# Two-layer transformer: gated head mixing, top-2 experts, then sixteen-head attention

A Trainium2 kernel in Tile, and a series of changes to it. Each change is traced through the code, then its result is given.

For each of 16 batches, the generator `before_attention` runs layer 0 (layernorm, per-head gated weights, a shared expert and 16 gated experts) and ends with the normalised, transposed tokens `x1T`. `attention(b)` then runs layer 1 over eight head pairs, and its `fill()` calls advance `before_attention(b + 1)` one yield at a time, so the two batches interleave. TensorE writes into eight PSUM banks (`ps_mm` 2, `ps_s` 3, `ps_t` 2, `ps_o` 1), VectorE and ScalarE evacuate them, and GpSimd does elementwise work in SBUF. Semaphores come from tracked reads and writes of tiles. A tile whose tag has no free slot waits until an earlier tile of that tag has had its last access.

## The inputs

The reference program's inputs, by name, type and shape:

~~~text
L0_attn_hidden_states: float32 [16, 512, 256]
L0_attn_qkv_w: float32 [768, 256]
L0_attn_q_norm_w: float32 [256]
L0_attn_k_norm_w: float32 [256]
L0_attn_lr_proj_w: float32 [12, 256]
L0_attn_lr_proj_b: float32 [12]
L0_attn_w0: float32 [4, 128, 64]
L0_attn_w1: float32 [4, 64, 128]
L0_attn_w2: float32 [4, 128, 64]
L0_ffn_centroids: float32 [16, 256]
L0_ffn_expert_biases: float32 [16]
L0_ffn_Wr: float32 [16, 256, 256]
L0_ffn_br: float32 [16, 256]
L0_ffn_Ws: float32 [2, 256, 256]
L0_ffn_bs: float32 [2, 256]
L1_attn_gamma: float32 [256]
L1_attn_w_qkv: float32 [256, 3072]
L1_attn_w_out: float32 [1024, 256]
L1_ffn_weight: float32 [256, 256]
L1_ffn_alpha: float32 [1]
L1_ffn_bias: float32 [256]
~~~

## The kernel

This version passes the check below.

~~~python
import math
from contextlib import ExitStack
import concourse.bass as bass
import concourse.tile as tile
from concourse import mybir
from concourse.bass import ts
from concourse.masks import make_identity
from concourse._compat import with_exitstack
F32 = mybir.dt.float32
AF = mybir.ActivationFunctionType
ALU = mybir.AluOpType
AX = mybir.AxisListType
PSUM = bass.MemoryType.PSUM
P = 128
B, S, D = 16, 512, 256
NT = S // P
ND = D // P
NH0, DH0 = 4, 64
HID = 128
NE = 16
NEP = NE // 2
H1, DH1 = 16, 64
NP1 = H1 // 2
INNER = H1 * DH1
@with_exitstack
def two_layer_kernel(
    ctx: ExitStack,
    tc: tile.TileContext,
    x: bass.AP,
    wq0: bass.AP,
    qnw: bass.AP,
    w0: bass.AP,
    w1: bass.AP,
    w2: bass.AP,
    cent: bass.AP,
    ebias: bass.AP,
    wr: bass.AP,
    br: bass.AP,
    ws: bass.AP,
    bs: bass.AP,
    gamma: bass.AP,
    wqkv: bass.AP,
    wout: bass.AP,
    wf: bass.AP,
    alpha: bass.AP,
    fbias: bass.AP,
    out: bass.AP,
):
    nc = tc.nc
    const = ctx.enter_context(tc.tile_pool(name="const", bufs=1))
    act = ctx.enter_context(tc.tile_pool(name="act", bufs=1))
    small = ctx.enter_context(tc.tile_pool(name="small", bufs=2))
    att = ctx.enter_context(tc.tile_pool(name="att", bufs=2))
    ps_mm = ctx.enter_context(tc.tile_pool(name="ps_mm", bufs=2, space=PSUM))
    ps_s = ctx.enter_context(tc.tile_pool(name="ps_s", bufs=3, space=PSUM))
    ps_t = ctx.enter_context(tc.tile_pool(name="ps_t", bufs=2, space=PSUM))
    ps_o = ctx.enter_context(tc.tile_pool(name="ps_o", bufs=1, space=PSUM))
    def mm_bank(name):
        return ps_mm.tile([P, 512], F32, tag="mm", name=name)
    def load_x(b):
        t = act.tile([P, NT, D], F32, tag="x", name=f"x_{b}")
        nc.sync.dma_start(out=t, in_=x[b].rearrange("(p t) d -> p t d", t=NT))
        return t
    xs = {0: load_x(0)}
    def const_tile(shape, name):
        return const.tile(shape, F32, tag=name, name=name)
    wq0_sb = const_tile([P, ND, D], "wq0_sb")
    nc.scalar.dma_start(out=wq0_sb, in_=wq0.rearrange("(c p) o -> p c o", p=P))
    cent_sb = const_tile([P, ND, NE], "cent_sb")
    nc.scalar.dma_start(out=cent_sb, in_=cent)
    ebias_sb = const_tile([P, NE], "ebias_sb")
    nc.scalar.dma_start(out=ebias_sb, in_=ebias.partition_broadcast(P))
    qnw_sb = const_tile([P, D], "qnw_sb")
    nc.scalar.dma_start(out=qnw_sb, in_=qnw.partition_broadcast(P))
    w0_sb = const_tile([P, NH0 // 2, HID], "w0_sb")
    nc.sync.dma_start(out=w0_sb, in_=w0.rearrange("j p f -> p j f"))
    w2_sb = const_tile([P, NH0 // 2, HID], "w2_sb")
    nc.sync.dma_start(out=w2_sb, in_=w2.rearrange("j p f -> p j f"))
    w1_sb = const_tile([P, NH0, DH0], "w1_sb")
    nc.sync.dma_start(out=w1_sb, in_=w1)
    br_sb = const_tile([NE, D], "br_sb")
    nc.sync.dma_start(out=br_sb, in_=br)
    ws_raw = act.tile([P, 2, ND, D], F32, tag="hid", name="ws_raw")
    nc.sync.dma_start(out=ws_raw, in_=ws)
    bs_raw = act.tile([P, 2 * D], F32, tag="sig", name="bs_raw")
    nc.sync.dma_start(out=bs_raw, in_=bs.partition_broadcast(P))
    wr_sb = const_tile([P, ND, NE * D], "wr_sb")
    for c in range(ND):
        nc.scalar.dma_start(out=wr_sb[:, c], in_=wr[:, c])
    gamma_sb = const_tile([P, ND], "gamma_sb")
    nc.sync.dma_start(out=gamma_sb, in_=gamma)
    alpha_sb = const_tile([P, 1], "alpha_sb")
    nc.sync.dma_start(out=alpha_sb, in_=alpha.partition_broadcast(P))
    fbias_sb = const_tile([P, D], "fbias_sb")
    nc.sync.dma_start(out=fbias_sb, in_=fbias.partition_broadcast(P))
    wqkv_sb = const_tile([P, ND, 3 * INNER], "wqkv_sb")
    for c in range(ND):
        nc.sync.dma_start(out=wqkv_sb[:, c], in_=wqkv[ts(c, P), :])
    wout_sb = const_tile([P, NP1, D], "wout_sb")
    nc.scalar.dma_start(out=wout_sb, in_=wout.rearrange("(k p) o -> p k o", p=P))
    ident = const_tile([P, P], "ident")
    make_identity(nc, ident)
    eps5 = const_tile([P, 1], "eps5")
    nc.gpsimd.memset(eps5, 1e-5)
    eps6 = const_tile([P, 1], "eps6")
    nc.gpsimd.memset(eps6, 1e-6)
    ones = const_tile([P, P], "ones")
    nc.gpsimd.memset(ones, 1.0)
    ws_sb = const_tile([P, ND, D], "ws_sb")
    bs_sb = const_tile([P, D], "bs_sb")
    nc.vector.tensor_tensor(ws_sb, ws_raw[:, 0], ws_raw[:, 1], ALU.add)
    nc.vector.tensor_scalar(ws_sb, ws_sb, 0.5, None, ALU.mult)
    nc.vector.tensor_tensor(bs_sb, bs_raw[:, :D], bs_raw[:, D:], ALU.add)
    nc.vector.tensor_scalar(bs_sb, bs_sb, 0.5, None, ALU.mult)
    wf_sb = const_tile([P, ND, D], "wf_sb")
    def prepare_layer1():
        g1 = const_tile([P, ND], "g1")
        nc.vector.tensor_scalar(g1, gamma_sb, 1.0, math.sqrt(D), ALU.add, ALU.mult)
        for c in range(ND):
            for j in range(3):
                w = wqkv_sb[:, c, ts(j, INNER)]
                nc.vector.tensor_scalar(
                    w, w, g1[:, c : c + 1], DH1**-0.5 if j == 0 else 1.0, ALU.mult, ALU.mult
                )
        w_raw = act.tile([P, ND, D], F32, tag="tmp", name="w_raw")
        nc.sync.dma_start(out=w_raw, in_=wf.rearrange("(c p) o -> p c o", p=P))
        asum = const_tile([P, 1], "asum")
        nc.scalar.activation(wf_sb, w_raw, AF.Abs, accum_out=asum)
        tot = mm_bank("tot")
        nc.tensor.matmul(tot[:, 0:1], ones, asum, start=True, stop=True)
        thr = const_tile([P, 2], "thr")
        inv = 1.0 / (D * D)
        nc.vector.tensor_scalar(thr[:, 0:1], tot[:, 0:1], inv, 0.7, ALU.mult, ALU.mult)
        nc.vector.tensor_scalar(thr[:, 1:2], thr[:, 0:1], -1.0, None, ALU.mult)
        nc.vector.tensor_scalar(wf_sb, w_raw, thr[:, 0:1], alpha_sb, ALU.is_gt, ALU.mult)
        nc.vector.tensor_scalar(w_raw, w_raw, thr[:, 1:2], alpha_sb, ALU.is_lt, ALU.mult)
        nc.vector.tensor_tensor(wf_sb, wf_sb, w_raw, ALU.subtract)
    junk = const_tile([P, D], "junk")
    def square_sums(dst, src):
        for t in range(NT):
            nc.scalar.activation(junk, src[:, t], AF.Square, accum_out=dst[:, t : t + 1])
    def layernorm(dst, src, name):
        mean = small.tile([P, NT], F32, tag="mean", name=f"mean_{name}")
        nc.vector.tensor_reduce(mean, src, AX.X, ALU.add)
        nc.vector.tensor_scalar(mean, mean, 1.0 / D, None, ALU.mult)
        for t in range(NT):
            nc.vector.tensor_scalar(
                dst[:, t], src[:, t], mean[:, t : t + 1], None, ALU.subtract
            )
        rstd = small.tile([P, NT], F32, tag="rstd", name=f"rstd_{name}")
        square_sums(rstd, dst)
        nc.scalar.activation(rstd, rstd, AF.Sqrt, bias=eps5, scale=1.0 / D)
        nc.vector.reciprocal(rstd, rstd)
        for t in range(NT):
            nc.vector.tensor_scalar(
                dst[:, t], dst[:, t], rstd[:, t : t + 1], None, ALU.mult
            )
    def transpose_tokens(dst, src, name):
        for c in range(ND):
            pt = mm_bank(f"tr_{name}_{c}")
            for t in range(NT):
                nc.tensor.transpose(pt[:, ts(t, P)], src[:, t, ts(c, P)], ident)
            nc.scalar.copy(dst[:, c], pt)
            yield
    def before_attention(b, ready):
        x_sb = xs.pop(b)
        xn = act.tile([P, NT, D], F32, tag="xn", name=f"xn_{b}")
        layernorm(xn, x_sb, f"a{b}")
        yield
        xnT = act.tile([P, ND, S], F32, tag="xnT", name=f"xnT_{b}")
        yield from transpose_tokens(xnT, xn, f"a{b}")
        acc = act.tile([P, NT, D], F32, tag="acc", name=f"acc_{b}", bufs=2)
        nc.gpsimd.tensor_tensor(acc, x_sb, xn, ALU.add)
        for t in range(NT):
            nc.gpsimd.tensor_tensor(acc[:, t], acc[:, t], bs_sb, ALU.add)
        if b + 1 < B:
            xs[b + 1] = load_x(b + 1)
        qw = act.tile([P, NT, D], F32, tag="qw", name=f"qw_{b}")
        ssq = small.tile([P, NT], F32, tag="ssq", name=f"ssq_{b}")
        for t2 in range(NT // 2):
            pq = mm_bank(f"pq_{b}_{t2}")
            for k in range(2):
                t = 2 * t2 + k
                for c in range(ND):
                    nc.tensor.matmul(
                        pq[:, ts(k, D)],
                        xnT[:, c, ts(t, P)],
                        wq0_sb[:, c],
                        start=(c == 0),
                        stop=(c == ND - 1),
                    )
                nc.scalar.activation(
                    junk, pq[:, ts(k, D)], AF.Square, accum_out=ssq[:, t : t + 1]
                )
                nc.vector.tensor_tensor(qw[:, t], pq[:, ts(k, D)], qnw_sb, ALU.mult)
            yield
        tmp = act.tile([P, NT, D], F32, tag="tmp", name=f"sq_{b}")
        nc.gpsimd.tensor_tensor(tmp, qw, qw, ALU.mult)
        hs = small.tile([P, NT, NH0], F32, tag="hs", name=f"hs_{b}")
        nc.vector.tensor_reduce(
            hs, tmp.rearrange("p t (h d) -> p t h d", d=DH0), AX.X, ALU.add
        )
        nc.vector.tensor_scalar(hs, hs, 2.0**-116, None, ALU.max)
        rq = small.tile([P, NT], F32, tag="rq", name=f"rq_{b}")
        nc.scalar.activation(rq, ssq, AF.Sqrt, bias=eps6, scale=1.0 / D)
        nc.scalar.activation(hs, hs, AF.Sqrt)
        nc.vector.reciprocal(rq, rq)
        rqb = rq.unsqueeze(2).to_broadcast([P, NT, NH0])
        fac = small.tile([P, NT, NH0], F32, tag="fac", name=f"fac_{b}")
        nc.vector.tensor_tensor(fac, hs, rqb, ALU.mult)
        nc.vector.tensor_scalar(fac, fac, 1e-5, None, ALU.add)
        nc.vector.reciprocal(fac, fac)
        nc.vector.tensor_tensor(fac, fac, rqb, ALU.mult)
        qv = qw.rearrange("p t (h d) -> p (t h) d", d=DH0)
        nc.gpsimd.tensor_tensor(
            qv,
            qv,
            fac.rearrange("p t h -> p (t h)").unsqueeze(2).to_broadcast([P, NT * NH0, DH0]),
            ALU.mult,
        )
        yield
        pr = mm_bank(f"pr_{b}")
        for t in range(NT):
            for c in range(ND):
                nc.tensor.matmul(
                    pr[:, ts(t, NE)],
                    xnT[:, c, ts(t, P)],
                    cent_sb[:, c],
                    start=(c == 0),
                    stop=(c == ND - 1),
                )
        lg = small.tile([P, NT, NE], F32, tag="lg", name=f"lg_{b}")
        nc.vector.tensor_tensor(
            lg,
            pr[:, : NT * NE].rearrange("p (t e) -> p t e", e=NE),
            ebias_sb.unsqueeze(1).to_broadcast([P, NT, NE]),
            ALU.add,
        )
        rmax = small.tile([P, NT], F32, tag="rmax", name=f"rmax_{b}")
        nc.vector.tensor_reduce(rmax, lg, AX.X, ALU.max)
        nc.vector.tensor_tensor(
            lg, lg, rmax.unsqueeze(2).to_broadcast([P, NT, NE]), ALU.subtract
        )
        nc.scalar.activation(lg, lg, AF.Exp)
        rsum = small.tile([P, NT], F32, tag="rsum", name=f"rsum_{b}")
        nc.vector.tensor_reduce(rsum, lg, AX.X, ALU.add)
        nc.vector.reciprocal(rsum, rsum)
        sm = small.tile([P, NT, NE + 8], F32, tag="sm", name=f"sm_{b}")
        nc.gpsimd.memset(sm[:, :, NE:], -1.0)
        nc.vector.tensor_tensor(
            sm[:, :, :NE], lg, rsum.unsqueeze(2).to_broadcast([P, NT, NE]), ALU.mult
        )
        yield
        top = small.tile([P, NT, 8], F32, tag="top", name=f"top_{b}")
        for t in range(NT):
            nc.vector.max(top[:, t], sm[:, t, :NE])
        nc.vector.memset(top[:, :, 2:], -1.0)
        rest = small.tile([P, NT, NE + 8], F32, tag="rest", name=f"rest_{b}")
        for t in range(NT):
            nc.vector.match_replace(rest[:, t], top[:, t], sm[:, t], 0.0)
        gate = small.tile([P, NT, NE], F32, tag="gate", name=f"gate_{b}")
        nc.vector.tensor_tensor(gate, sm[:, :, :NE], rest[:, :, :NE], ALU.subtract)
        yield
        qnT = act.tile([P, ND, S], F32, tag="qnT", name=f"qnT_{b}")
        yield from transpose_tokens(qnT, qw, f"q{b}")
        pg = mm_bank(f"pg_{b}")
        for t in range(NT):
            nc.tensor.transpose(pg[:NE, ts(t, P)], gate[:, t], ident)
        gateT = act.tile([NE, S], F32, tag="gateT", name=f"gateT_{b}")
        nc.scalar.copy(gateT, pg[:NE])
        yield
        hid = act.tile([P, NH0, S], F32, tag="hid", name=f"hid_{b}")
        for h in range(NH0):
            rows = slice((h % 2) * DH0, (h % 2 + 1) * DH0)
            p0 = mm_bank(f"p0_{b}_{h}")
            nc.tensor.matmul(p0, w0_sb[rows, h // 2], qnT[rows, h // 2], start=True, stop=True)
            p2 = mm_bank(f"p2_{b}_{h}")
            nc.tensor.matmul(p2, w2_sb[rows, h // 2], qnT[rows, h // 2], start=True, stop=True)
            sig = act.tile([P, S], F32, tag="sig", name=f"sig_{b}_{h}")
            nc.scalar.activation(sig, p0, AF.Sigmoid)
            nc.vector.tensor_tensor(hid[:, h], p0, sig, ALU.mult)
            nc.vector.tensor_tensor(hid[:, h], p2, hid[:, h], ALU.mult)
        yield
        for t in range(NT):
            tok = ts(t, P)
            po = mm_bank(f"po_{b}_{t}")[:, :D]
            nc.tensor.matmul(po, xnT[:, 0, tok], ws_sb[:, 0], start=True, stop=False)
            for h in range(NH0):
                nc.tensor.matmul(
                    po[:, ts(h, DH0)], hid[:, h, tok], w1_sb[:, h], start=False, stop=False
                )
            nc.tensor.matmul(po, gateT[:, tok], br_sb, start=False, stop=False)
            nc.tensor.matmul(po, xnT[:, 1, tok], ws_sb[:, 1], start=False, stop=True)
            nc.vector.tensor_tensor(acc[:, t], po, acc[:, t], ALU.add)
            yield
        for t in range(NT):
            for e2 in range(NEP):
                pe = mm_bank(f"pe_{b}_{t}_{e2}")
                for c in range(ND):
                    nc.tensor.matmul(
                        pe,
                        xnT[:, c, ts(t, P)],
                        wr_sb[:, c, ts(e2, 2 * D)],
                        start=(c == 0),
                        stop=(c == ND - 1),
                    )
                for k in range(2):
                    e = 2 * e2 + k
                    nc.vector.scalar_tensor_tensor(
                        acc[:, t],
                        pe[:, ts(k, D)],
                        gate[:, t, e : e + 1],
                        acc[:, t],
                        ALU.mult,
                        ALU.add,
                    )
                yield
        x1 = act.tile([P, NT, D], F32, tag="tmp", name=f"x1_{b}")
        layernorm(x1, acc, f"b{b}")
        nrm = small.tile([P, NT], F32, tag="nrm", name=f"nrm_{b}")
        square_sums(nrm, x1)
        nc.vector.tensor_scalar(nrm, nrm, 1e-24, None, ALU.max)
        nc.scalar.activation(nrm, nrm, AF.Sqrt)
        rnrm = small.tile([P, NT], F32, tag="rnrm", name=f"rnrm_{b}")
        nc.vector.reciprocal(rnrm, nrm)
        for t in range(NT):
            nc.vector.tensor_scalar(x1[:, t], x1[:, t], rnrm[:, t : t + 1], None, ALU.mult)
        yield
        x1T = act.tile([P, ND, S], F32, tag="x1T", name=f"x1T_{b}", bufs=2)
        ready[b] = (acc, nrm, x1T)
        yield from transpose_tokens(x1T, x1, f"b{b}")
    def attention(b, acc, nrm, x1T, fill):
        v = att.tile([P, NT, INNER], F32, tag="v", name=f"v_{b}", bufs=1)
        for t in range(NT):
            for n in range(INNER // 512):
                pv = mm_bank(f"pv_{b}_{t}_{n}")
                for c in range(ND):
                    nc.tensor.matmul(
                        pv,
                        x1T[:, c, ts(t, P)],
                        wqkv_sb[:, c, 2 * INNER + n * 512 : 2 * INNER + (n + 1) * 512],
                        start=(c == 0),
                        stop=(c == ND - 1),
                    )
                nc.scalar.copy(v[:, t, ts(n, 512)], pv)
        oT = att.tile([P, NP1, S], F32, tag="oT", name=f"oT_{b}", bufs=1)
        def project(p):
            qk = []
            for j in range(2):
                pp = mm_bank(f"pqk_{b}_{p}_{j}")
                for c in range(ND):
                    nc.tensor.matmul(
                        pp,
                        wqkv_sb[:, c, j * INNER + p * P : j * INNER + (p + 1) * P],
                        x1T[:, c],
                        start=(c == 0),
                        stop=(c == ND - 1),
                    )
                s = att.tile([P, S], F32, tag=f"qk{j}", name=f"qk_{b}_{p}_{j}")
                nc.scalar.copy(s, pp)
                qk.append(s)
            return qk
        def weights_step(p, qk, t, pt):
            q, k = qk
            banks = []
            for j in range(2):
                rows = slice(j * DH1, (j + 1) * DH1)
                sc = ps_s.tile([P, S], F32, tag="s", name=f"s_{b}_{p}_{j}_{t}")
                nc.tensor.matmul(sc, q[rows, ts(t, P)], k[rows], start=True, stop=True)
                banks.append(sc)
            nmax = small.tile([P, 2], F32, tag="nmax", name=f"nmax_{b}_{p}_{t}", bufs=4)
            ssum = small.tile([P, 2], F32, tag="ssum", name=f"ssum_{b}_{p}_{t}", bufs=4)
            for j in range(2):
                nc.vector.tensor_reduce(
                    nmax[:, j : j + 1], banks[j], AX.X, ALU.max, negate=True
                )
                w = att.tile([P, S], F32, tag="w", name=f"w_{b}_{p}_{j}_{t}", bufs=12)
                nc.scalar.activation(
                    w, banks[j], AF.Exp, bias=nmax[:, j : j + 1], accum_out=ssum[:, j : j + 1]
                )
                pt[j].append(w)
            nc.vector.reciprocal(ssum, ssum)
            for j in range(2):
                w = pt[j][-1]
                nc.gpsimd.tensor_scalar(w, w, ssum[:, j : j + 1], 1.0, ALU.mult, ALU.mult)
        def transposed(p, j, kc, pt):
            ptr = ps_t.tile([P, S], F32, tag="t", name=f"t_{b}_{p}_{j}_{kc}")
            for t in range(NT):
                nc.tensor.transpose(ptr[:, ts(t, P)], pt[j][t][:, ts(kc, P)], ident)
            wT = att.tile([P, S], F32, tag="wT", name=f"wT_{b}_{p}_{j}_{kc}", bufs=3)
            if kc % 2 == 0:
                nc.vector.tensor_copy(wT, ptr)
            else:
                nc.scalar.copy(wT, ptr)
            return wT
        def values(p, j, kc, wT, po):
            nc.tensor.matmul(
                po[ts(j, DH1)],
                v[:, kc, ts(2 * p + j, DH1)],
                wT,
                start=(kc == 0),
                stop=(kc == NT - 1),
            )
        previous = None
        for p in range(NP1 + 1):
            now = None
            if p < NP1:
                qk = project(p)
                now = ([], [])
            if previous is not None:
                po = ps_o.tile([P, S], F32, tag="o", name=f"o_{b}_{p}")
            pending = None
            for i in range(2 * NT):
                if now is not None and i % 2 == 0:
                    weights_step(p, qk, i // 2, now)
                if previous is not None:
                    j, kc = i // NT, i % NT
                    wT = transposed(p - 1, j, kc, previous)
                    if pending is not None:
                        values(p - 1, *pending, po)
                    pending = (j, kc, wT)
                fill()
            if previous is not None:
                values(p - 1, *pending, po)
                nc.vector.tensor_copy(oT[:, p - 1], po)
            previous = now
        for t in range(NT):
            nc.gpsimd.tensor_tensor(acc[:, t], acc[:, t], fbias_sb, ALU.add)
        for t in range(NT):
            pf = mm_bank(f"pf_{b}_{t}")
            for c in range(ND):
                nc.tensor.matmul(
                    pf[:, :D],
                    x1T[:, c, ts(t, P)],
                    wf_sb[:, c],
                    start=(c == 0),
                    stop=(c == ND - 1),
                )
            for k in range(NP1):
                nc.tensor.matmul(
                    pf[:, D:],
                    oT[:, k, ts(t, P)],
                    wout_sb[:, k],
                    start=(k == 0),
                    stop=(k == NP1 - 1),
                )
            nc.vector.scalar_tensor_tensor(
                acc[:, t], pf[:, :D], nrm[:, t : t + 1], acc[:, t], ALU.mult, ALU.add
            )
            nc.vector.tensor_tensor(acc[:, t], pf[:, D:], acc[:, t], ALU.add)
        nc.sync.dma_start(out=out[b].rearrange("(p t) d -> p t d", t=NT), in_=acc)
    ready = {}
    for _ in before_attention(0, ready):
        pass
    prepare_layer1()
    for b in range(B):
        steps = before_attention(b + 1, ready) if b + 1 < B else iter(())
        attention(b, *ready.pop(b), fill=lambda: next(steps, None))
        for _ in steps:
            pass
_OUT = (B, S, D)
def kernel(**inputs):
    import numpy as np
    import concourse.bacc as bacc
    from concourse.bass_utils import run_bass_kernel_spmd
    a = {k: np.asarray(v) for k, v in inputs.items()}
    def chunks(w):
        w = np.moveaxis(w, -1, 0)
        w = w.reshape(ND, P, *w.shape[1:])
        return np.moveaxis(w, 0, 1)
    def pairs(w):
        return w.transpose(0, 2, 1).reshape(NH0 // 2, 2 * DH0, HID)
    laid = {
        "x": a["L0_attn_hidden_states"],
        "wq0": a["L0_attn_qkv_w"][:D].T,
        "qnw": a["L0_attn_q_norm_w"],
        "w0": pairs(a["L0_attn_w0"]),
        "w1": a["L0_attn_w1"].transpose(2, 0, 1),
        "w2": pairs(a["L0_attn_w2"]),
        "cent": chunks(a["L0_ffn_centroids"]),
        "ebias": a["L0_ffn_expert_biases"],
        "wr": chunks(a["L0_ffn_Wr"]).reshape(P, ND, NE * D),
        "br": a["L0_ffn_br"],
        "ws": chunks(a["L0_ffn_Ws"]).transpose(0, 2, 1, 3),
        "bs": a["L0_ffn_bs"].reshape(-1),
        "gamma": a["L1_attn_gamma"].reshape(ND, P).T,
        "wqkv": a["L1_attn_w_qkv"],
        "wout": a["L1_attn_w_out"],
        "wf": a["L1_ffn_weight"].T,
        "alpha": a["L1_ffn_alpha"],
        "fbias": a["L1_ffn_bias"],
    }
    nc = bacc.Bacc("TRN2", target_bir_lowering=False, num_devices=1)
    arrays, args = {}, []
    for name, v in laid.items():
        v = np.ascontiguousarray(v)
        arrays[f"in_{name}_dram"] = v
        args.append(
            nc.dram_tensor(
                f"in_{name}_dram", v.shape, mybir.dt.from_np(v.dtype), kind="ExternalInput"
            ).ap()
        )
    args.append(nc.dram_tensor("out_0_dram", _OUT, F32, kind="ExternalOutput").ap())
    with tile.TileContext(nc) as tc:
        two_layer_kernel(tc, *args)
    r = run_bass_kernel_spmd(nc, [arrays], core_ids=[0])
    return r.results[0]["out_0_dram"]
~~~

## The check

Each version is built for the chip and then run in the instruction-level simulator with its race detector on. The run must end, and the outputs must be finite and agree with the reference within bounds. A version can fail by a data race (a PSUM bank conflict among them), a semaphore race, a deadlock, NaN or inf, wrong values, a read of memory that it has not written, or a refusal by the build. The simulator fills memory that was never written with NaN and refuses most reads of bytes that still belong to an earlier tile. Tile gives a tile its slot at its first write; tiles of one tag take their slots in the order in which the code first writes them, while other ready work may be reordered; a deadlock over slots is found when the kernel is built.

## Change 1, to the kernel above

~~~diff
--- before.py
+++ after.py
@@ -360,7 +360,7 @@
                 nc.scalar.copy(s, pp)
                 qk.append(s)
             return qk
-        def weights_step(p, qk, t, pt):
+        def weights_step(p, qk, t, pt, state):
             q, k = qk
             banks = []
             for j in range(2):
@@ -374,7 +374,7 @@
                 nc.vector.tensor_reduce(
                     nmax[:, j : j + 1], banks[j], AX.X, ALU.max, negate=True
                 )
-                w = att.tile([P, S], F32, tag="w", name=f"w_{b}_{p}_{j}_{t}", bufs=12)
+                w = att.tile([P, S], F32, tag="w", name=f"w_{b}_{p}_{j}_{t}", bufs=16)
                 nc.scalar.activation(
                     w, banks[j], AF.Exp, bias=nmax[:, j : j + 1], accum_out=ssum[:, j : j + 1]
                 )
@@ -412,7 +412,7 @@
             pending = None
             for i in range(2 * NT):
                 if now is not None and i % 2 == 0:
-                    weights_step(p, qk, i // 2, now)
+                    weights_step(p, qk, i // 2, now, None)
                 if previous is not None:
                     j, kc = i // NT, i % NT
                     wT = transposed(p - 1, j, kc, previous)
~~~

The change raises the "w" tag in att from 12 slots to 16 and gives weights_step an added state parameter, which its call passes as None. Two things are to be checked: whether every call of weights_step matches its new signature without state being used in the body, and whether the four added [P, S] F32 slots fit in SBUF beside all other pools.

The only call is `weights_step(p, qk, i // 2, now, None)`, five arguments for the five parameters of `def weights_step(p, qk, t, pt, state):`. The body uses `p`, `qk`, `t` and `pt` and never names `state`. The call binds, and the instructions traced are the same.

A [P, S] F32 tile takes 512 × 4 bytes, 2 KiB per partition. In att, `v` and `oT` take 16 KiB each, `qk0` and `qk1` 8 KiB together, "wT" 6 KiB, and "w" with 16 slots 32 KiB: 78 KiB. const takes about 79.4 KiB, led by `wr_sb` at 32, `wqkv_sb` at 24 and `wout_sb` at 8. act takes 52 KiB: "hid", "acc" and "x1T" at 8 each, six tags at 4 and two at 2. small takes about 3.75 KiB.

The Trainium skill's SBUF page gives ≈208 KiB usable per partition. const, act and small together use about 135 KiB, which leaves about 73 KiB. att asks for 78 KiB, so the pool cannot be placed.

Verdict: the build refuses it.

Result: the version was refused by the build.

~~~text
ValueError: Not enough space for pool "att" with 78 kb per partition, max_allocated=0 in MemoryType.SB. There was 72.6875 kb per partition left
  Pool allocated at kernel.py:53
  line 505, in kernel: two_layer_kernel(tc, *args)
~~~

## Change 2, to the kernel above

~~~diff
--- before.py
+++ after.py
@@ -326,7 +326,7 @@
         for t in range(NT):
             nc.vector.tensor_scalar(x1[:, t], x1[:, t], rnrm[:, t : t + 1], None, ALU.mult)
         yield
-        x1T = act.tile([P, ND, S], F32, tag="x1T", name=f"x1T_{b}", bufs=2)
+        x1T = act.tile([P, ND, S], F32, tag="x1T", name=f"x1T_{b}")
         ready[b] = (acc, nrm, x1T)
         yield from transpose_tokens(x1T, x1, f"b{b}")
     def attention(b, acc, nrm, x1T, fill):
~~~

The change drops bufs=2 from the x1T tile, so the "x1T" tag takes the act pool's default of one slot. Two things are to be checked: whether attention(b) can issue its last reads of x1T_{b} before fill() reaches the first write of x1T_{b+1}, and whether project and the pf matmuls can always obtain a ps_mm bank while transpose_tokens holds its own.

`before_attention` yields 49 times before the `x1T` line: 1 + 2 + 2 + 3 + 2 + 1 + 1 + 4 + 32 + 1. `attention` calls `fill()` eight times per `p`, so fills 49 to 56 fall in `p` = 6. With `b` = 0, fill 50 issues the transposes into `tr_b1_0` and their copy into `x1T_1`, and fill 51 does the same with `tr_b1_1`. The reads of `x1T_0` in `project(7)` and in the `pf` matmuls come later in the code.

`ps_mm` has two "mm" slots. The rest of `p` = 6 calls no `mm_bank`, so the next "mm" tile in code order is the first `pp` of `project(7)`, and both slots belong to the two transpose tiles.

Each of those tiles is freed by `nc.scalar.copy(dst[:, c], pt)`. That copy is a write of `x1T_1`, which needs the single "x1T" slot, and `x1T_0` holds it until `project(7)` and `pf` have read it. `project(7)` waits for a bank, the banks wait for the copies, and the copies wait for `project(7)`. Nothing can move.

Verdict: it deadlocks.

Result: the version deadlocked.

~~~text
DeadlockException: Deadlock detected!
Tile x_3_2251 (needed by I-2252, InstDMACopy from kernel.py::62) is waiting for a slot of tag 'x' of pool 'act' (bufs=1); all of that tag's slots are held by x_2_669.
Tile sm_4_5500 (needed by I-5501, InstMemset from kernel.py::249) is waiting for a slot of tag 'sm' of pool 'small' (bufs=2); all of that tag's slots are held by sm_2_2336, sm_3_3918.
Tile pqk_0_7_0_1880 (needed by I-1881, InstMatmult from kernel.py::352) is waiting for a slot of tag 'mm' of pool 'ps_mm' (bufs=2); all of that tag's slots are held by tr_b1_0_1773, tr_b1_1_1802.
Tile x1T_1_1772 (needed by I-1778, InstTensorCopy from kernel.py::163) is waiting for a slot of tag 'x1T' of pool 'act' (bufs=1); all of that tag's slots are held by x1T_0_524.
[cut]
~~~

## Change 3, to the kernel above

This one passes the check and is taken as given; a later change starts from it.

~~~diff
--- before.py
+++ after.py
@@ -48,6 +48,7 @@
 ):
     nc = tc.nc
     const = ctx.enter_context(tc.tile_pool(name="const", bufs=1))
+    stage = ctx.enter_context(tc.tile_pool(name="stage", bufs=1))
     act = ctx.enter_context(tc.tile_pool(name="act", bufs=1))
     small = ctx.enter_context(tc.tile_pool(name="small", bufs=2))
     att = ctx.enter_context(tc.tile_pool(name="att", bufs=2))
@@ -135,25 +136,18 @@
         nc.vector.tensor_scalar(wf_sb, w_raw, thr[:, 0:1], alpha_sb, ALU.is_gt, ALU.mult)
         nc.vector.tensor_scalar(w_raw, w_raw, thr[:, 1:2], alpha_sb, ALU.is_lt, ALU.mult)
         nc.vector.tensor_tensor(wf_sb, wf_sb, w_raw, ALU.subtract)
-    junk = const_tile([P, D], "junk")
-    def square_sums(dst, src):
-        for t in range(NT):
-            nc.scalar.activation(junk, src[:, t], AF.Square, accum_out=dst[:, t : t + 1])
     def layernorm(dst, src, name):
-        mean = small.tile([P, NT], F32, tag="mean", name=f"mean_{name}")
-        nc.vector.tensor_reduce(mean, src, AX.X, ALU.add)
-        nc.vector.tensor_scalar(mean, mean, 1.0 / D, None, ALU.mult)
+        st = small.tile([P, NT, 6], F32, tag="bn_st", name=f"st_{name}")
+        mv = small.tile([P, NT, 2], F32, tag="bn_mv", name=f"mv_{name}")
+        for t in range(NT):
+            nc.vector.bn_stats(st[:, t], src[:, t])
+            nc.vector.bn_aggr(mv[:, t], st[:, t])
+        rstd = small.tile([P, NT], F32, tag="rstd", name=f"rstd_{name}")
+        nc.scalar.activation(rstd, mv[:, :, 1], AF.Sqrt, bias=eps5)
+        nc.vector.reciprocal(rstd, rstd)
         for t in range(NT):
             nc.vector.tensor_scalar(
-                dst[:, t], src[:, t], mean[:, t : t + 1], None, ALU.subtract
-            )
-        rstd = small.tile([P, NT], F32, tag="rstd", name=f"rstd_{name}")
-        square_sums(rstd, dst)
-        nc.scalar.activation(rstd, rstd, AF.Sqrt, bias=eps5, scale=1.0 / D)
-        nc.vector.reciprocal(rstd, rstd)
-        for t in range(NT):
-            nc.vector.tensor_scalar(
-                dst[:, t], dst[:, t], rstd[:, t : t + 1], None, ALU.mult
+                dst[:, t], src[:, t], mv[:, t, 0:1], rstd[:, t : t + 1], ALU.subtract, ALU.mult
             )
     def transpose_tokens(dst, src, name):
         for c in range(ND):
@@ -177,6 +171,7 @@
             xs[b + 1] = load_x(b + 1)
         qw = act.tile([P, NT, D], F32, tag="qw", name=f"qw_{b}")
         ssq = small.tile([P, NT], F32, tag="ssq", name=f"ssq_{b}")
+        junk = act.tile([P, D], F32, tag="junk", name=f"junk_{b}")
         for t2 in range(NT // 2):
             pq = mm_bank(f"pq_{b}_{t2}")
             for k in range(2):
@@ -318,7 +313,8 @@
         x1 = act.tile([P, NT, D], F32, tag="tmp", name=f"x1_{b}")
         layernorm(x1, acc, f"b{b}")
         nrm = small.tile([P, NT], F32, tag="nrm", name=f"nrm_{b}")
-        square_sums(nrm, x1)
+        for t in range(NT):
+            nc.scalar.activation(junk, x1[:, t], AF.Square, accum_out=nrm[:, t : t + 1])
         nc.vector.tensor_scalar(nrm, nrm, 1e-24, None, ALU.max)
         nc.scalar.activation(nrm, nrm, AF.Sqrt)
         rnrm = small.tile([P, NT], F32, tag="rnrm", name=f"rnrm_{b}")
~~~

## Change 4, on top of change 3

This one passes the check and is taken as given; some later changes start from it.

~~~diff
--- before.py
+++ after.py
@@ -48,7 +48,6 @@
 ):
     nc = tc.nc
     const = ctx.enter_context(tc.tile_pool(name="const", bufs=1))
-    stage = ctx.enter_context(tc.tile_pool(name="stage", bufs=1))
     act = ctx.enter_context(tc.tile_pool(name="act", bufs=1))
     small = ctx.enter_context(tc.tile_pool(name="small", bufs=2))
     att = ctx.enter_context(tc.tile_pool(name="att", bufs=2))
~~~

## Change 5, on top of change 4

~~~diff
--- before.py
+++ after.py
@@ -146,7 +146,7 @@
         nc.vector.reciprocal(rstd, rstd)
         for t in range(NT):
             nc.vector.tensor_scalar(
-                dst[:, t], src[:, t], mv[:, t, 0:1], rstd[:, t : t + 1], ALU.subtract, ALU.mult
+                dst[:, t], dst[:, t], rstd[:, t : t + 1], None, ALU.mult
             )
     def transpose_tokens(dst, src, name):
         for c in range(ND):
~~~

The change makes the last tensor_scalar of layernorm read dst instead of src and multiply by rstd only, with no subtraction of mv's mean. Two things are to be checked: whether dst[:, t] has been written in its current tile, xn or x1, before this instruction reads it, and whether the values scaled by rstd have had the mean removed.

In the version it starts from, `layernorm` writes `dst` at one line only, this last `tensor_scalar`. Before it, `bn_stats` reads `src` and writes `st`, `bn_aggr` writes `mv`, and the square root and reciprocal write `rstd`. The first call is `layernorm(xn, x_sb, f"a{b}")` with `b` = 0, right after `xn` is allocated. The batch's data lies in `x_sb`, and no instruction has put anything into `xn_0`.

The changed line at `t` = 0 takes `dst[:, t]` as its input: 256 values on 128 partitions of `xn_0`. The tile gets its slot from this same instruction's output, and the "xn" slot has had no earlier tile. The input is memory never written, and the read is refused there.

The mean is a second fault. `mv[:, t, 0:1]` is no longer read and the only operation is the product with `rstd`, so nothing is centred and `src` never reaches `dst`. That would show only in values computed later; the unwritten read is met first. A chip would scale leftover bytes, so the result is wrong there too.

Verdict: it reads memory that it has not written, or goes out of bounds.

Result: the version read memory that it had not written, or went out of bounds.

~~~text
RuntimeError: Attempt to read data for sbuf tensor xn_0_133 (id: 30) accessed memory that's uninitialized
~~~

## Change 6, to the kernel above

~~~diff
--- before.py
+++ after.py
@@ -48,6 +48,7 @@
 ):
     nc = tc.nc
     const = ctx.enter_context(tc.tile_pool(name="const", bufs=1))
+    stage = ctx.enter_context(tc.tile_pool(name="stage", bufs=1))
     act = ctx.enter_context(tc.tile_pool(name="act", bufs=1))
     small = ctx.enter_context(tc.tile_pool(name="small", bufs=2))
     att = ctx.enter_context(tc.tile_pool(name="att", bufs=2))
@@ -122,7 +123,7 @@
                 nc.vector.tensor_scalar(
                     w, w, g1[:, c : c + 1], DH1**-0.5 if j == 0 else 1.0, ALU.mult, ALU.mult
                 )
-        w_raw = act.tile([P, ND, D], F32, tag="tmp", name="w_raw")
+        w_raw = stage.tile([P, ND, D], F32, tag="stage", name="w_raw")
         nc.sync.dma_start(out=w_raw, in_=wf.rearrange("(c p) o -> p c o", p=P))
         asum = const_tile([P, 1], "asum")
         nc.scalar.activation(wf_sb, w_raw, AF.Abs, accum_out=asum)
~~~

The change adds a one-slot stage pool and allocates w_raw there instead of under the "tmp" tag of act. Two things are to be checked: whether w_raw keeps its data from the wf load through the final subtract into wf_sb, and whether the additional [P, ND, D] F32 slot fits in SBUF beside const, act, small and att.

The load from `wf` is the first write of `w_raw`. The `AF.Abs` activation and the `ALU.is_gt` line read it, the `ALU.is_lt` line overwrites it element for element, and the subtract into `wf_sb` reads it last. Both comparisons need `thr`, which comes from `tot`, which comes from `asum`, so they follow the `AF.Abs` pass. `prepare_layer1()` is called once and no other tile carries the tag "stage", so the one slot is never claimed by another tile. "tmp" now passes straight from `x1_0` to `sq_1`.

[P, ND, D] F32 is 2 × 256 × 4 bytes, 2 KiB per partition. const takes about 79.4 KiB. act stays at 52 KiB, since "tmp" still needs 4 KiB for the [P, NT, D] tiles. small takes about 3.75 KiB, and att 70 KiB: 16 + 16 for `v` and `oT`, 8 for the q and k tiles, 24 for "w" and 6 for "wT".

With stage the sum is about 207.2 KiB. The Trainium skill's SBUF page gives ≈208 KiB usable, so every pool is placed.

Verdict: it passes the check.

Result: the version passed the check.

## Change 7, on top of change 4

~~~diff
--- before.py
+++ after.py
@@ -321,7 +321,7 @@
         for t in range(NT):
             nc.vector.tensor_scalar(x1[:, t], x1[:, t], rnrm[:, t : t + 1], None, ALU.mult)
         yield
-        x1T = act.tile([P, ND, S], F32, tag="x1T", name=f"x1T_{b}", bufs=2)
+        x1T = act.tile([P, ND, S], F32, tag="x1T", name=f"x1T_{b}")
         ready[b] = (acc, nrm, x1T)
         yield from transpose_tokens(x1T, x1, f"b{b}")
     def attention(b, acc, nrm, x1T, fill):
~~~

The change removes bufs=2 from the x1T allocation, leaving the "x1T" tag with the single slot that act gives by default. Two things are to be checked: whether ps_mm banks held by transpose_tokens for x1T_{b+1} can be released without waiting on later matmuls of attention(b), and whether all reads of x1T_{b} can precede the first write of x1T_{b+1}.

A "mm" bank written by `transpose_tokens` is read only by `nc.scalar.copy(dst[:, c], pt)`, and that copy must run before the bank is free. For `x1T_1` the two tiles are `tr_b1_0` and `tr_b1_1`, and `ps_mm` has two slots. The generator yields 49 times before the `x1T` line, so fills 50 and 51 of `attention(0)` issue these tiles. At eight fills per `p`, both fall in `p` = 6, and the next "mm" tile in code order is the first `pp` of `project(7)`. The copies write `x1T_1`, so they need the "x1T" slot, of which there is now one.

That slot is held by `x1T_0` until its last read. `project(7)` still has to read `x1T[:, c]`, and after it the `pf` matmuls read `x1T[:, c, ts(t, P)]`.

The circle has three waits. `project(7)` needs one of two banks, both held by the transposes. The transposes' copies need the slot of `x1T_0`. `x1T_0` is freed only after `project(7)` and `pf`. No step can go first.

Verdict: it deadlocks.

Result: the version deadlocked.

~~~text
DeadlockException: Deadlock detected!
Tile x_3_2247 (needed by I-2248, InstDMACopy from kernel.py::62) is waiting for a slot of tag 'x' of pool 'act' (bufs=1); all of that tag's slots are held by x_2_666.
Tile sm_4_5495 (needed by I-5496, InstMemset from kernel.py::243) is waiting for a slot of tag 'sm' of pool 'small' (bufs=2); all of that tag's slots are held by sm_2_2333, sm_3_3914.
Tile acc_2_2241 (needed by I-2242, InstTensorTensor from kernel.py::166) is waiting for a slot of tag 'acc' of pool 'act' (bufs=2); all of that tag's slots are held by acc_0_164, acc_1_660.
Tile x1T_1_1769 (needed by I-1775, InstTensorCopy from kernel.py::156) is waiting for a slot of tag 'x1T' of pool 'act' (bufs=1); all of that tag's slots are held by x1T_0_522.
[cut]
~~~
